# A change to a kernel

A Trainium2 kernel in Tile for eight cores. Each change is traced through the code before it is run; then its result is given, and at the end why.

## The inputs

From the reference program:

~~~python
kernel_name = 'mk_adj_resnorm_d2_adj_r2_e45fdf'
~~~

The reference program's inputs, by name, type and shape, before any split over the cores:

~~~text
x: bfloat16 [64, 128, 128]
adj: bfloat16 [64, 128, 128]
L0_gnn_widths: bfloat16 [20]
L0_gnn_offsets: bfloat16 [20]
L0_gnn_w_in2f: bfloat16 [128, 128]
L0_gnn_fw1: bfloat16 [20, 128]
L0_gnn_fb1: bfloat16 [128]
L0_gnn_fw2: bfloat16 [128, 128]
L0_gnn_fb2: bfloat16 [128]
L0_gnn_ow1: bfloat16 [128, 128]
L0_gnn_ob1: bfloat16 [128]
L0_gnn_ow2: bfloat16 [128, 128]
L0_gnn_ob2: bfloat16 [128]
L1_gnn_W: bfloat16 [128, 128]
L1_gnn_b: bfloat16 [128]
~~~

## The kernel

This version passes the check below. Parts that the changes do not touch are left out, as marked.

~~~python
import math
import concourse.bass as bass
import concourse.tile as tile
from concourse import mybir
from concourse.replica_groups import PhysicalAddress, get_dma_mask_from_physical, logical_to_physical_core_id
F32 = mybir.dt.float32
BF16 = mybir.dt.bfloat16
I16 = mybir.dt.int16
I32 = mybir.dt.int32
ACT = mybir.ActivationFunctionType
ALU = mybir.AluOpType
P = 128
B = 8
NS = 7
NO = 16
R = 20
LOG2 = math.log(2.0)
SQ = math.sqrt(math.pi) / 2
EPS = 1e-5
MAGIC = 1.5 * 2.0**23
CORES = [list(range(8))]
NC_ = 4
PE, AC, DV, PO = "pe", "act", "dve", "pool"
SLOTS = {"a": 1, "h": 2, "w": 2, "t": 4, "q": 1, "S": 3, "Z": 3}
HOP = {PE: 196, AC: 174, DV: 160, PO: 80}
class Plan:
    def __init__(self):
        self.ops, self.writers, self.tiles, self.rows, self.held = [], {}, {}, {}, {}
    def op(self, eng, cost, reads, writes, fn, tile=None, at=0, bias=0, row=None):
# ... lines 30 to 33 left out
        deps = [w for r in reads for w in self.writers.get(r, ())]
        deps += [w for r in writes for w in self.writers.get(r, ())]
        self.ops.append(dict(eng=eng, cost=cost, deps=sorted(set(deps)), fn=fn, at=at, tile=tile, bias=bias, prev=prev, keys=list(reads) + list(writes)))
# ... lines 37 to 40 left out
    def order(self):
        ops = self.ops
# ... lines 43 to 99 left out
def kernel(tc, ins, outs):
# ... lines 101 to 104 left out
    with tc.sbuf_pool(name="const", bufs=1) as cp, \
         tc.sbuf_pool(name="work", bufs=1) as wp, \
         tc.psum_pool(name="psum", bufs=1) as pp:
        def sb(name, shape, dt=BF16):
            return cp.tile(shape, dt, name=name)
# ... lines 110 to 112 left out
        prm = sb("prm", [R, P + 2])
        sp.dma_start(out=A[:, 0:4, :], in_=adj[:, 0:4, :])
        act.dma_start(out=A[:, 4:8, :], in_=adj[:, 4:8, :])
        sp.dma_start(out=prm[:, 0:P], in_=ins["L0_gnn_fw1"])
        sp.dma_start(out=prm[:, P:P + 1], in_=ins["L0_gnn_widths"].unsqueeze(1))
        sp.dma_start(out=prm[:, P + 1:P + 2], in_=ins["L0_gnn_offsets"].unsqueeze(1))
# ... lines 119 to 127 left out
        sp.dma_start(out=fb1[:], in_=ins["L0_gnn_fb1"].unsqueeze(1))
        sp.dma_start(out=fw2[:], in_=ins["L0_gnn_fw2"])
        sp.dma_start(out=rows[:, 0, :], in_=ins["L0_gnn_fb2"].unsqueeze(0))
        sp.dma_start(out=ow1[:], in_=ins["L0_gnn_ow1"])
        sp.dma_start(out=ob1[:], in_=ins["L0_gnn_ob1"].unsqueeze(1))
        sp.dma_start(out=ow2[:], in_=ins["L0_gnn_ow2"])
        sp.dma_start(out=rows[:, 1, :], in_=ins["L0_gnn_ob2"].unsqueeze(0))
        sp.dma_start(out=Wn[:], in_=ins["L1_gnn_W"])
        sp.dma_start(out=rows[:, 2, :], in_=ins["L1_gnn_b"].unsqueeze(0))
        ones = sb("ones", [P, P])
        avg = sb("avg", [P, P])
        ident = sb("ident", [P, P])
        halfpi = sb("halfpi", [P, 1], F32)
        zc = sb("zc", [P, 1], F32)
        epsc = sb("epsc", [P, 1], F32)
        mhalf = sb("mhalf", [P, 2], F32)
        nl = sb("nl", [P, 2, P])
# ... lines 145 to 151 stand in the diff
        KHI = K32[:].bitcast(BF16).rearrange("p (n t) -> p n t", t=2)
        c128 = sb("c128", [P, B, NS], I16)
        iotaS = sb("iotaS", [P, P, NS])
        tri = sb("tri", [P, P])
# ... lines 156 to 160 left out
        scl = sb("scl", [120, 1], F32)
        nbias = sb("nbias", [120, 1], F32)
        fw1_bd = sb("fw1_bd", [120, 6, P])
        AT = sb("AT", [P, B, P])
        ATf = AT[:].rearrange("p b i -> p (b i)")
# ... lines 166 to 169 left out
        dx = sb("dx", [P, 10, R, 6])
        sn = sb("sn", [P, 56], F32)
        YR = sb("YR", [P, B, 2, P])
        XT = sb("XT", [P, B, P])
        FT = sb("FT", [120, 10, P])
        fb1f = sb("fb1f", [P, 1], F32)
# ... lines 176 to 179 left out
        S0 = sb("S0", [P, 1])
        FB = sb("FB", [P, B, P])
        neg = sb("neg", [P, B, P])
        negc = sb("negc", [P, 1], F32)
# ... lines 184 to 194 stand in the diff
        OH = sb("OH", [P, B, P, NS])
        CW = sb("CW", [P, P])
        YC = sb("YC", [P, B, P])
        M = sb("M", [P, B, P])
# ... lines 199 to 209 left out
        ovc = sb("ovc", [P, 5], F32)
        ovb = sb("ovb", [P, 4])
        jrow = sb("jrow", [P, P], I16)
        OHJ = sb("OHJ", [P, B, P])
        ZO = sb("ZO", [P, P])
# ... lines 215 to 226 stand in the diff
        brow = sb("brow", [P, 2, P])
        rn = sb("rn", [P, B], F32)
        crow = sb("crow", [P, P])
        orow = sb("orow", [P, P])
        N = 2 * P
        EV = [sb(f"EV{c}", [P, 8, N]) for c in range(NC_)]
        AG = sb("AG", [P, NC_, N])
        ZW = sb("ZW", [P, P])
        ZT = sb("ZT", [P, P])
        T = {}
        pl = Plan()
        half = [pp.tile([P, 512], F32, name=f"half{k}") for k in range(2)]
        def ps(key, tag, shape=None, dt=F32):
# ... lines 240 to 245 left out
            T[key] = pp.tile(list(shape), dt, name=key.replace(".", "_"), tag=tag, bufs=SLOTS[tag])
            return T[key]
        def work(key, tag, shape, dt=BF16, bufs=4):
            T[key] = wp.tile(list(shape), dt, name=key.replace(".", "_"), tag=tag, bufs=SLOTS.get(tag, bufs))
# ... lines 250 to 252 left out
        def add(eng, cost, reads, writes, tile=None, at=0, bias=0, row=None):
            def deco(fn):
                pl.op(eng, cost, reads, writes, fn, tile, at, bias, row)
                return fn
            return deco
        def warm(t, n):
            for k in range(n):
                pe.matmul(t[:], lhsT=ones[:], rhs=ones[:].unsqueeze(1).to_broadcast([P, 4, P]), start=True, stop=True)
        for key, cost, fn in (
            ("ones", 141, lambda: dve.memset(ones[:], 1.0)),
            ("sel0", 385, lambda: dve.memset(sel6[:], 0.0)),
# ... lines 264 to 270 stand in the diff
            ("d80", 39, lambda: dve.memset(d8[:], 0.0)),
            ("FB", 335, lambda: dve.memset(FB[:], 0.0)),
            ("dr0", 39, lambda: dve.memset(dr[:], 0.0)),
        ):
            pl.op(DV, cost, [], [key], fn, bias=1e6 if key == "ones" else 0 if key in ("FB", "dr0") else 20000)
        for key, cost, fn in (
            ("ident", 238, lambda: pool.affine_select(out=ident[:], in_=ones[:], pattern=[[-1, P]], compare_op=ALU.is_equal,
# ... lines 278 to 286 left out
            ("tri", 238, lambda: pool.affine_select(out=tri[:], in_=ones[:], pattern=[[1, P]], compare_op=ALU.is_gt,
# ... lines 288 to 290 left out
            ("fb1f", 124, lambda: pool.tensor_copy(out=fb1f[:], in_=fb1[:])),
# ... lines 292 to 294 left out
        ):
            b = {"ident": 1e6, "K16": 9e5, "c128": 8e5, "iotaS": 7e5}.get(key, 0)
            pl.op(PO, cost, ["ones"], [key], fn, at={"fb1f": 6500, "ob1f": 9000}.get(key, 450), bias=b)
        @add(AC, 1283, [], ["sinld"], bias=1e6)
        def _():
            act.preload_act_table(ACT.Sin)
            act.dma_start(out=X[:], in_=ins["x"].rearrange("b i c -> i b c"))
        @add(DV, 131, ["ident"], ["selR"], bias=30000)
        def _():
            dve.tensor_copy(out=selR[:], in_=ident[0:R, 0:R].unsqueeze(2).to_broadcast([R, R, 6]))
        @add(DV, 131, ["ident", "sel0"], ["sel6"], bias=30000)
        def _():
            dve.tensor_copy(
                out=sel6[:].rearrange("p (a b) -> p a b", b=121)[:, :, 0:120].rearrange("p a (r u) -> p a r u", u=6)[:, :, :, 0],
                in_=ident[0:R, 0:R].unsqueeze(1).to_broadcast([R, 6, R]))
        ps("psw", "q")
        for h in range(2):
            @add(PE, 428 if h else 428 + 5 * 427, ["ident"] + (["psT"] if h else []), ["psT", f"psT{h}"], at=3600 if h else 650,
                 tile=("w", "psT") if h == 0 else None, bias=1e6)
            def _(h=h):
                if h == 0:
                    ps("psT", "w", (P, B, P), BF16)
                    warm(T["psw"], 5)
                for b in range(4 * h, 4 * h + 4):
                    pe.transpose(T["psT"][:, b, :], A[:, b, :], ident[:])
            @add(AC, 478, [f"psT{h}", "psT"], [f"AT{h}"], bias=1e6)
            def _(h=h):
                act.copy(out=AT[:, 4 * h:4 * h + 4, :], in_=T["psT"][:, 4 * h:4 * h + 4, :])
        for k in range(2):
            @add(PE, 330, ["sel6"], [f"psBD{k}"], at=4000, tile=("h", f"psBD{k}"))
            def _(k=k):
                t = ps(f"psBD{k}", "h")
                for u in range(3 * k, 3 * k + 3):
                    pe.matmul(t[0:120, (u % 3) * P:(u % 3 + 1) * P], lhsT=sel6[:, u * 120:(u + 1) * 120],
                              rhs=prm[:, 0:P], start=True, stop=True)
            @add(DV, 465, [f"psBD{k}"], [f"fw1{k}"])
            def _(k=k):
                dve.tensor_copy(out=fw1_bd[:, 3 * k:3 * k + 3, :].rearrange("p u g -> p (u g)"), in_=T[f"psBD{k}"][0:120, 0:3 * P])
        @add(PE, 350, ["AT0", "AT1", "selR", "ident"], ["psM"], at=5500, tile=("t", "psM"))
        def _():
            t = ps("psM", "t")
# ... lines 336 to 357 stand in the diff
                sl = slice(512 * h, 512 * h + 512)
                dve.scalar_tensor_tensor(out=KHI[:, sl, 1], in0=ATf[:, sl], scalar=5.0, in1=ATf[:, sl],
                                         op0=ALU.is_lt, op1=ALU.mult)
            @add(DV, 808, [f"K32{h}"], [f"K8{h}"])
            def _(h=h):
                for b in range(4 * h, 4 * h + 4):
                    dve.max(out=K8[:, b, :], in_=K32[:, b * P:(b + 1) * P])
        @add(DV, 98, ["K80", "K81", "d80"], ["d8"])
        def _():
            dve.tensor_scalar(out=d8[:, 0:56].rearrange("p (b s) -> p b s", s=NS), in0=K8h[:, :, 0:NS, 1], scalar1=0.0,
                              scalar2=None, op0=ALU.max)
        @add(DV, 381, ["d8"], ["dx"])
        def _():
            dve.tensor_copy(out=dx[:], in_=d8[:].rearrange("p (g u) -> p g u", u=6).unsqueeze(2).to_broadcast([P, 10, R, 6]))
        @add(AC, 1040, ["AT0", "AT1", "sinld", "halfpi"], ["SR"])
        def _():
            act.activation(YR[:, :, 1, :], AT[:], ACT.Sin, bias=halfpi[:], scale=-math.pi / 10)
        @add(AC, 233 + 1283, ["d8", "SR"], ["sn", "derf"], bias=1000)
        def _():
            act.activation(sn[:], d8[:, 0:56], ACT.Sin, bias=halfpi[:], scale=-math.pi / 10)
            act.preload_act_table(ACT.Derivative_Erf)
        for g, (g0, g1) in enumerate(((0, 4), (4, 8), (8, 10))):
            @add(PE, mm(128 * (g1 - g0)) + (427 * 3 if g == 0 else 0), ["dx", "ident"], [f"psD{g}"], tile=("h", f"psD{g}"))
            def _(g=g, g0=g0, g1=g1):
                t = ps(f"psD{g}", "h")
                if g == 0:
                    warm(t, 1)
                for q in range(g0, g1):
                    pe.matmul(t[0:120, (q - g0) * P:(q - g0 + 1) * P], lhsT=dx[:, q, :, :].rearrange("p r u -> p (r u)"),
                              rhs=ident[:], start=True, stop=True)
            @add(AC, 365 if g == 2 else 700, [f"psD{g}", "scl", "derf"], [f"FT{g}"] + ([] if g < 2 else []))
            def _(g=g, g0=g0, g1=g1):
                act.activation(FT[:, g0:g1, :].rearrange("p g n -> p (g n)"), T[f"psD{g}"][0:120, 0:(g1 - g0) * P],
                               ACT.Derivative_Erf, bias=nbias[:], scale=scl[:])
        @add(AC, 1283, ["FT0", "FT1", "FT2"], ["spld"])
        def _():
            act.preload_act_table(ACT.Softplus)
        @add(PE, 860, ["ident"], ["psX"], at=5500, tile=("w", "psX"))
        def _():
            t = ps("psX", "w", (P, B, P), BF16)
            for b in range(B):
                pe.transpose(t[:, b, :], X[:, b, :], ident[:])
        @add(AC, 904, ["psX"], ["XT"])
        def _():
            act.copy(out=XT[:], in_=T["psX"][:])
        for h in range(2):
            @add(PE, 428, ["XT"], [f"psY{h}"], at=6000, tile=("aw"[h], f"psY{h}"))
            def _(h=h):
                t = ps(f"psY{h}", "aw"[h])
                for b in range(4):
                    pe.matmul(t[:, b * P:(b + 1) * P], lhsT=XT[:, 4 * h + b, :], rhs=w_in[:], start=True, stop=True)
            @add(DV, 602, [f"psY{h}"], [f"Y{h}"])
            def _(h=h):
                dve.tensor_copy(out=YR[:, 4 * h:4 * h + 4, 0, :], in_=T[f"psY{h}"][:].rearrange("p (b f) -> p b f", f=P))
        @add(DV, 185, ["K80", "K81", "c128"], ["idx2"])
        def _():
            dve.tensor_tensor(out=idx2[:], in0=K8l[:, :, 0:NS, 0].unsqueeze(2).to_broadcast([P, B, 2, NS]),
                              in1=c128[:].unsqueeze(2).to_broadcast([P, B, 2, NS]), op=ALU.subtract)
# ... lines 416 to 424 left out
            def _(b=b):
                pool.tensor_tensor(out=YW[:, b, :, :], in0=YR[:, b, 0:1, :].to_broadcast([P, NS, P]),
                                   in1=w2[:, b, 0, :].unsqueeze(2).to_broadcast([P, NS, P]), op=ALU.mult)
# ... lines 428 to 433 left out
        for key, t, w, row, at in (("crow", crow, fw2, 0, 7500), ("orow", orow, ow2, 1, 9500)):
            @add(PE, 330, ["nl0", "nl1", "ones"], ["ps" + key], at=at, tile=("t", "ps" + key))
            def _(key=key, w=w, row=row):
                psC = ps("ps" + key, "t")
# ... lines 438 to 440 left out
            @add(AC, 158, ["ps" + key], [key + "h"])
            def _(key=key, t=t):
                act.copy(out=t[:], in_=T["ps" + key][:, 0:P])
            @add(DV, 202, [key + "h", "ps" + key], [key])
            def _(key=key, t=t):
                dve.tensor_tensor(out=t[64:128, :], in0=T["ps" + key][64:128, 0:P], in1=t[64:128, :], op=ALU.subtract)
        @add(PE, 60, ["fw10", "FT2"], ["psZ"], tile=("t", "psZ"))
        def _():
            pe.matmul(ps("psZ", "t")[:, 0:1], lhsT=fw1_bd[:, 2, :], rhs=FT[:, 9, 0:1], start=True, stop=True)
        @add(AC, 145, ["psZ", "spld", "fb1f"], ["S0"])
        def _():
            act.activation(S0[:], T["psZ"][:, 0:1], ACT.Softplus, bias=fb1f[:], scale=SQ)
        @add(PE, 115, ["S0", "crow", "avg"], ["psZ2"], tile=("t", "psZ2"))
        def _():
            t = ps("psZ2", "t")
            pe.matmul(t[:, 0:P], lhsT=avg[:], rhs=crow[:], start=True, stop=False)
            pe.matmul(t[:, 0:P], lhsT=S0[:, 0:1].to_broadcast([P, P]), rhs=fw2[:], start=False, stop=True)
        @add(AC, 158, ["psZ2"], ["CW"])
        def _():
            act.copy(out=CW[:], in_=T["psZ2"][:, 0:P])
        @add(DV, 602, ["CW", "Y0", "Y1"], ["YC"])
        def _():
            dve.tensor_tensor(out=YC[:], in0=YR[:, :, 0, :], in1=CW[:].unsqueeze(1).to_broadcast([P, B, P]), op=ALU.mult)
        @add(DV, 335, ["AT0", "AT1"], ["M"])
        def _():
            dve.tensor_scalar(out=M[:], in0=AT[:], scalar1=0.0, scalar2=None, op0=ALU.is_equal)
        span = [(u // 2, (0, 4) if u % 2 == 0 else (4, NS)) for u in range(2 * B)]
        for u, (b, (s0, s1)) in enumerate(span):
# ... lines 469 to 471 left out
            @add(PE, mm(n * P), ["fw10", "fw11"] + [f"FT{min(q // 24, 2)}" for q in qs], [f"pH{u}"], tile=("h", f"pH{u}"), row="pH")
            def _(u=u, qs=qs):
                t = ps(f"pH{u}", "h")
                for k, q in enumerate(qs):
                    pe.matmul(t[:, k * P:(k + 1) * P], lhsT=fw1_bd[:, q % 6, :], rhs=FT[:, q // 6, :], start=True, stop=True)
            @add(AC, 145 + 106 * n, [f"pH{u}", "fb1f", "spld"], [f"S{u}"], tile=("S", f"S{u}"), row="S")
            def _(u=u, n=n):
                t = work(f"S{u}", "S", [P, 512])
                act.activation(t[:, 0:n * P], T[f"pH{u}"][:, 0:n * P], ACT.Softplus, bias=fb1f[:], scale=SQ)
            @add(PE, mm(2 * n * P), [f"S{u}", "crow", "avg"], [f"pW{u}"], tile=("w", f"pW{u}"), row="pW")
            def _(u=u, n=n):
                t = ps(f"pW{u}", "w")
                pe.matmul(t[:, 0:n * P], lhsT=avg[:], rhs=crow[:].unsqueeze(1).to_broadcast([P, n, P]), start=True, stop=False)
                for s in range(n):
                    pe.matmul(t[:, s * P:(s + 1) * P], lhsT=T[f"S{u}"][:, s * P:(s + 1) * P], rhs=fw2[:], start=False,
                              stop=(s == n - 1))
            @add(DV, 69 + 134 * n, [f"pW{u}", f"YW{b}"], [f"Z{u}"], tile=("Z", f"Z{u}"), row="Z")
            def _(u=u, b=b, n=n, s0=s0, s1=s1):
                t = work(f"Z{u}", "Z", [P, 4, P])
                dve.tensor_tensor(out=t[:, 0:n, :], in0=T[f"pW{u}"][:, 0:n * P].rearrange("p (s f) -> p s f", f=P),
                                  in1=YW[:, b, s0:s1, :], op=ALU.mult)
            @add(PE, mm(n * P) + (115 if u % 4 == 3 else 0), [f"Z{u}", f"OH{b}"] + (["YC", "M"] if u % 4 == 3 else []), [f"psA{c}"],
                 tile=("a", f"psA{c}") if u % 4 == 0 else None, row="psA")
            def _(u=u, b=b, c=c, k=k, n=n, s0=s0):
                if u % 4 == 0:
                    ps(f"psA{c}", "a")
                t = T[f"psA{c}"]
                for s in range(n):
                    pe.matmul(t[:, k * P:(k + 1) * P], lhsT=T[f"Z{u}"][:, s, :], rhs=OH[:, b, :, s0 + s],
                              start=(u % 4 == 0 and s == 0), stop=False)
                if u % 4 == 3:
                    for kk in range(2):
# ... lines 504 to 510 stand in the diff
            @add(DV, 263, [f"K8{b // 4}"], ["KO"])
            def _(b=b):
                dve.scalar_tensor_tensor(out=KO[:, b, :], in0=K32[:, b * P:(b + 1) * P], scalar=K8[:, b, 7:8],
                                         in1=K32[:, b * P:(b + 1) * P], op0=ALU.is_lt, op1=ALU.mult)
        for d in range(len(pl.ops) - B, len(pl.ops)):
            pl.ops[d]["deps"] = [x for x in pl.ops[d]["deps"] if x < len(pl.ops) - B]
        @add(DV, 77, ["K80", "K81"], ["O8a"])
        def _():
            dve.max(out=O8[:, 0:8], in_=K8[:, :, 7])
        @add(DV, 1135, ["KO"], ["O8b"])
        def _():
            dve.max(out=O8[:, 8:16], in_=KO[:].rearrange("p b i -> p (b i)"))
        for k, o8 in enumerate(("O8a", "O8b")):
            @add(DV, 77, [o8], [f"ov{k}"])
            def _(k=k):
                dve.tensor_scalar(out=ov[:, 8 * k:8 * k + 8], in0=OHI[:, 8 * k:8 * k + 8, 1], scalar1=0.0, scalar2=0.0,
                                  op0=ALU.is_gt, op1=ALU.add, accum_out=cnt[:, k:k + 1])
        @add(DV, 70, ["ov0", "ov1"], ["cntb"])
        def _():
            dve.tensor_copy(out=cntb[:], in_=cnt[:])
        @add(DV, 77, ["ov0", "ov1"], ["big0"])
        def _():
            dve.tensor_scalar(out=big[:].rearrange("p k s -> p (k s)"), in0=ov[:], scalar1=-1000.0, scalar2=1000.0,
                              op0=ALU.mult, op1=ALU.add)
# ... lines 535 to 546 stand in the diff
        @add(PE, 60, ["cntb", "ffb", "ones"], ["psFl"], tile=("t", "psFl"))
        def _():
            t = ps("psFl", "t")
            for k, v in enumerate((cntb[:, 0:1], cntb[:, 1:2], ffb[:])):
                pe.matmul(t[:, 0:1], lhsT=ones[:], rhs=v, start=(k == 0), stop=(k == 2))
        @add(DV, 77, ["psFl"], ["nf"])
        def _():
            dve.tensor_scalar(out=nf[:], in0=T["psFl"][:, 0:1], scalar1=-1.0, scalar2=None, op0=ALU.is_lt)
        @add(DV, 77, ["psFl"], ["flag"])
        def _():
            dve.tensor_scalar(out=flag[:], in0=T["psFl"][:, 0:1], scalar1=-1.0, scalar2=None, op0=ALU.is_gt)
        def dense():
# ... lines 559 to 600 stand in the diff
            pe.matmul(psS[:, 0:1], lhsT=tri[:], rhs=cntb[:, 0:1], start=True, stop=False)
            pe.matmul(psS[:, 0:1], lhsT=tri[:], rhs=cntb[:, 1:2], start=False, stop=False)
            pe.matmul(psS[:, 1:2], lhsT=tri[:], rhs=cntb[:, 0:1], start=False, stop=False)
            pe.matmul(psS[:, 1:2], lhsT=tri[:], rhs=cntb[:, 1:2], start=False, stop=False)
            pe.matmul(psS[:, 1:2], lhsT=ident[:], rhs=cntb[:, 0:1], start=False, stop=True)
        @add(DV, 85, ["psS", "big"], ["posb"])
        def _():
            dve.tensor_tensor(out=posb[:].rearrange("p (k s) -> p k s", s=8),
                              in0=T["psS"][:, 0:2].unsqueeze(2).to_broadcast([P, 2, 8]), in1=big[:], op=ALU.add)
        @add(DV, 1135, ["posb", "iotaO"], ["PS"])
        def _():
            dve.tensor_tensor(out=PS[:], in0=iotaO[:], in1=posb[:].unsqueeze(1).to_broadcast([P, P, NO]), op=ALU.is_equal)
        @add(DV, 77, ["O8a", "O8b"], ["cb"])
        def _():
            dve.tensor_single_scalar(out=cb[:], in_=O16[:, :, 0], scalar=896, op=ALU.bitwise_and)
        @add(DV, 77, ["O8a", "O8b"], ["vals0"])
        def _():
            dve.tensor_copy(out=vals[:, :, 0], in_=OHI[:, :, 1])
        @add(DV, 77, ["cb"], ["vals2"])
        def _():
            dve.tensor_copy(out=vals[:, :, 2], in_=cb[:])
        @add(DV, 85, ["cb"], ["vals1"])
        def _():
            dve.tensor_tensor(out=vals[:, :, 1], in0=O16[:, :, 0], in1=cb[:], op=ALU.subtract)
        @add(PE, 920, ["PS", "vals0", "vals1", "vals2", "vals3"], ["psV"], tile=("t", "psV"))
        def _():
            t = ps("psV", "t")
            for s in range(NO):
                pe.matmul(t[:, 0:4], lhsT=PS[:, :, s], rhs=vals[:, s, :], start=(s == 0), stop=(s == NO - 1))
        @add(DV, 69, ["psV"], ["ovc"])
        def _():
            dve.tensor_copy(out=ovc[:, 0:4], in_=T["psV"][:, 0:4])
# ... lines 633 to 651 stand in the diff
            pe.matmul(t[:, 0:P], lhsT=ovb[:, 2:3].to_broadcast([P, P]), rhs=ident[:], start=True, stop=False)
            pe.matmul(t[:, 0:P], lhsT=ovb[:, 3:4].to_broadcast([P, P]), rhs=ident[:], start=False, stop=True)
        @add(DV, 198, ["psJ"], ["jrow"])
        def _():
            dve.tensor_copy(out=jrow[:], in_=T["psJ"][:, 0:P])
        @add(DV, 602, ["jrow", "jcolx"], ["OHJ"])
        def _():
            dve.tensor_tensor(out=OHJ[:], in0=jcolx[:], in1=jrow[:].unsqueeze(1).to_broadcast([P, B, P]), op=ALU.is_equal)
        @add(PE, 900, ["OHJ", "Y0", "Y1", "SR"], ["psG"], tile=("t", "psG"))
        def _():
            t = ps("psG", "t")
            for b in range(B):
                pe.matmul(t[:, 0:2 * P], lhsT=OHJ[:, b, :], rhs=YR[:, b, :, :].rearrange("p t f -> p (t f)"),
                          start=(b == 0), stop=(b == B - 1))
        @add(AC, 158, ["psG"], ["YG"])
        def _():
            act.copy(out=YG[:], in_=T["psG"][:, 0:P])
        @add(DV, 263, ["psG", "iota", "ovc"], ["wov0"])
        def _():
            dve.scalar_tensor_tensor(out=sg[:], in0=iota[:, 0:P], scalar=ovc[:, 1:2], in1=T["psG"][:, P:2 * P],
                                     op0=ALU.is_equal, op1=ALU.mult, accum_out=wov[:])
        @add(DV, 70, ["wov0"], ["wov"])
        def _():
            dve.tensor_tensor(out=wov[:], in0=wov[:], in1=wov[:], op=ALU.mult)
# ... lines 676 to 693 stand in the diff
            pe.matmul(t[:, 0:P], lhsT=avg[:], rhs=crow[:], start=True, stop=False)
            pe.matmul(t[:, 0:P], lhsT=So[:], rhs=fw2[:], start=False, stop=True)
        @add(DV, 202, ["pWo", "YG"], ["ZO"])
        def _():
            dve.tensor_tensor(out=ZO[:], in0=T["pWo"][:, 0:P], in1=YG[:], op=ALU.mult)
        @add(PE, 60, ["ZO"], ["psZT"], tile=("t", "psZT"))
        def _():
            pe.transpose(ps("psZT", "t", (P, P), BF16), ZO[:], ident[:])
        @add(AC, 158, ["psZT"], ["ZT"])
        def _():
            act.copy(out=ZT[:], in_=T["psZT"])
        @add(PE, 60, ["ZT"], ["psZW"], at=9500, tile=("t", "psZW"))
        def _():
            pe.matmul(ps("psZW", "t")[:, 0:P], lhsT=ZT[:], rhs=ow1[:], start=True, stop=True)
        @add(AC, 158, ["psZW", "nf"], ["ZW"])
        def _():
            act.activation(ZW[:], T["psZW"][:, 0:P], ACT.Copy, scale=nf[:])
        @add(PO, 1849, ["rn", "ident"], ["DG"])
        def _():
            pool.tensor_tensor(out=DG[:], in0=ident[:].unsqueeze(1).to_broadcast([P, B, P]),
                               in1=rn[:].unsqueeze(2).to_broadcast([P, B, P]), op=ALU.mult)
        for h in range(4):
            @add(PE, mm(256), ["DG"], [f"psN{h}"], tile=("t", f"psN{h}"))
            def _(h=h):
                t = ps(f"psN{h}", "t")
                for b in range(2):
                    pe.matmul(t[:, b * P:(b + 1) * P], lhsT=A[:, 2 * h + b, :], rhs=DG[:, 2 * h + b, :], start=True, stop=True)
            @add(AC, 264, [f"psN{h}"], [f"AN{h}"])
            def _(h=h):
                act.copy(out=AN[:, 2 * h:2 * h + 2, :].rearrange("p b f -> p (b f)"), in_=T[f"psN{h}"])
        @add(PE, 120, ["ident", "ones"], ["psWT"], at=11000, tile=("t", "psWT"))
        def _():
            pe.transpose(ps("psWT", "t", (P, P), BF16), Wn[:], ident[:])
        @add(AC, 316, ["psWT"], ["WT2"])
        def _():
            act.copy(out=WT2[:, 0, :], in_=T["psWT"])
            act.activation(WT2[:, 1, :], T["psWT"], ACT.Copy, scale=0.01)
        @add(PE, 60, ["ones"], ["psB"], at=11000, tile=("t", "psB"))
        def _():
            pe.matmul(ps("psB", "t")[:, 0:P], lhsT=ones[0:1, :], rhs=rows[:, 2, :], start=True, stop=True)
        @add(AC, 316, ["psB"], ["brow"])
        def _():
            act.activation(brow[:, 0, :], T["psB"][:, 0:P], ACT.Copy, scale=0.5)
            act.activation(brow[:, 1, :], T["psB"][:, 0:P], ACT.Copy, scale=0.005)
# ... lines 738 to 758 left out
                def _():
                    rs = work(key + ".rs", "rs", [P, 2], F32)
                    act.activation(rs[:], T[key + ".mv"][:, :, 1], ACT.Sqrt, bias=epsc[:], scale=1.0)
# ... lines 762 to 781 left out
        for c in range(NC_):
# ... lines 783 to 791 left out
            def _(c=c):
                t = work(f"S2.{c}", "S2", [P, N])
                act.activation(t[:], T[f"ps2.{c}"][:, 0:N], ACT.Softplus, bias=ob1f[:], scale=1.0)
# ... lines 795 to 807 left out
            @add(PE, mm(N), [f"X1.{c}", f"AN{c}"], [f"psG1.{c}"], tile=(tg, f"psG1.{c}"))
            def _(c=c, lo=lo, tg=tg):
                t = ps(f"psG1.{c}", tg)
                for b in range(2):
                    pe.matmul(t[:, b * P:(b + 1) * P], lhsT=T[f"X1.{c}"][:, b, :], rhs=AN[:, lo + b, :], start=True, stop=True)
            @add(AC, 264, [f"psG1.{c}"], [f"G1.{c}"])
            def _(c=c):
                act.copy(out=work(f"G1.{c}", "G1", [P, N])[:], in_=T[f"psG1.{c}"][:, 0:N])
            @add(PE, 3 * mm(N), [f"G1.{c}", "WT2", "brow", "avg"], [f"psO.{c}", f"psOd.{c}"], tile=(tg, f"psO.{c}"))
            def _(c=c, tg=tg):
                t = ps(f"psO.{c}", tg)
                pe.matmul(t[:, 0:N], lhsT=avg[:], rhs=brow[:, 0:1, :].to_broadcast([P, 2, P]), start=True, stop=False)
# ... lines 820 to 823 left out
            @add(AC, 264, [f"psO.{c}"], [f"U.{c}"])
            def _(c=c):
                act.activation(work(f"U.{c}", "U", [P, N])[:], T[f"psO.{c}"][:, 0:N], ACT.Relu, scale=0.99)
            @add(PE, 5 * mm(N), [f"G1.{c}", f"X1.{c}", "WT2", "brow", "avg", f"psOd.{c}"], [f"psQ.{c}"], tile=("qhwa"[c], f"psQ.{c}"))
            def _(c=c, tw=tw):
                t = ps(f"psQ.{c}", "qhwa"[c])
                pe.matmul(t[:, 0:N], lhsT=avg[:], rhs=brow[:, 1:2, :].to_broadcast([P, 2, P]), start=True, stop=False)
                for b in range(2):
                    for q in range(2):
                        pe.matmul(t[64 * b:64 * b + 64, q * P:(q + 1) * P], lhsT=ident[:, q:P:2], rhs=T[f"X1.{c}"][:, b, :],
# ... lines 834 to 838 left out
            @add(PE, mm(N), [f"U.{c}", "ident"], [f"psQ.{c}"])
            def _(c=c):
                pe.matmul(T[f"psQ.{c}"][:, 0:N], lhsT=ident[:], rhs=T[f"U.{c}"][:], start=False, stop=True)
            def src2(c=c):
                return [T[f"psQ.{c}"][:, q * P:(q + 1) * P] for q in range(2)]
            def dst2(c=c):
                return EV[c][:, 0, :].rearrange("p (t f) -> p t f", f=P)
            norm(f"psQ.{c}", src2, dst2, False)
            apply(f"psQ.{c}", f"OUT.{c}", src2, dst2, c)
# ... lines 848 to 853 stand in the diff
        def send(c):
            for arm in tc.SwitchCoreId([EN.Pool, EN.SP]):
                rank = arm.logical % 8
                node = dict(node_id=arm.node_id_4)
# ... lines 858 to 863 left out
                else:
                    cc.wait_entry_barrier(synchronizes=[EV[c][:, 1:8, :]])
                    cc.wait_inc(cc.sems[c], sum(m.bit_count() for m in masks[1:]), acquire=[EV[c][:, 1:8, :]])
# ... lines 867 to 876 stand in the diff
~~~

## The check

Each version is built for the chip and then run in the instruction-level simulator with its race detector on. The run must end, and the outputs must be finite and agree with the reference within bounds. A version can fail by a data race, a semaphore race, a deadlock, NaN or inf, wrong values, a read of memory that it has not written, or a refusal by the build. The simulator fills memory that was never written with NaN and refuses most reads of bytes that still belong to an earlier tile. Tile gives a tile its slot at its first write; tiles of one tag take their slots in the order in which the code first writes them, while other ready work may be reordered; a deadlock over slots is found when the kernel is built.

## Change 1, to the kernel above

~~~diff
--- before.py
+++ after.py
@@ -145,7 +145,6 @@
         sel6 = sb("sel6", [R, 6 * 121])
         selR = sb("selR", [R, R, 6])
         d8 = sb("d8", [P, 60])
-        einv = sb("einv", [P, R], F32)
         hi = float(-0.69140625)
         K32 = sb("K32", [P, B * P], F32)
         K16 = K32[:].bitcast(I16).rearrange("p (n t) -> p n t", t=2)
@@ -184,11 +183,12 @@
         ffb = sb("ffb", [P, 1])
         nf = sb("nf", [P, 1], F32)
         flag = sb("flag", [P, 1], I32)
-        dr = sb("dr", [P, 66])
-        dxr = sb("dxr", [P, 11, R, 6])
-        FTr = sb("FTr", [120, 11, P])
-        wr = sb("wr", [P, 64], F32)
-        kr = sb("kr", [P, 64], F32)
+        dr = sb("dr", [P, 6])
+        dxr = sb("dxr", [P, R, 6])
+        yr = sb("yr", [P, P])
+        FTr = sb("FTr", [120, P])
+        wr = sb("wr", [P, 4], F32)
+        kr = sb("kr", [P, 4], F32)
         Sr = sb("Sr", [P, 512])
         Zr = sb("Zr", [P, 4, P])
         YW = sb("YW", [P, B, NS, P])
@@ -215,12 +215,9 @@
         OHI2 = sb("OHI2", [P, B * P])
         wov = sb("wov", [P, 1], F32)
         sg = sb("sg", [P, P])
-        dxo = sb("dxo", [P, R], F32)
-        FOT = sb("FOT", [P, R])
-        FO = sb("FO", [R, P])
+        FO = sb("FO", [120, P])
         So = sb("So", [P, P])
         YG = sb("YG", [P, P])
-        ro = sb("ro", [P, 2, R], F32)
         AN = sb("AN", [P, B, P])
         DG = sb("DG", [P, B, P])
         WT2 = sb("WT2", [P, 2, P])
@@ -264,7 +261,6 @@
             ("halfpi", 8, lambda: dve.memset(halfpi[:], math.pi / 2)),
             ("epsc", 8, lambda: dve.memset(epsc[:], EPS)),
             ("mhalf", 9, lambda: dve.memset(mhalf[:], -0.5)),
-            ("einv", 28, lambda: dve.memset(einv[:], math.exp(-1.0))),
             ("nl0", 141, lambda: dve.memset(nl[:, 0, :], hi)),
             ("nl1", 141, lambda: dve.memset(nl[:, 1, :], -LOG2 - hi)),
             ("avg", 141, lambda: dve.memset(avg[:], 1.0 / 64)),
@@ -336,22 +332,16 @@
             for b in range(B):
                 pe.matmul(t[:, b:b + 1], lhsT=AT[:, b, :], rhs=ones[:, 0:1], start=True, stop=True)
             pe.matmul(t[0:120, 8:10], lhsT=selR[:].rearrange("p r u -> p (r u)"), rhs=prm[:, P:P + 2], start=True, stop=True)
-            for k in range(2):
-                pe.matmul(t[:, 10 + k * R:10 + (k + 1) * R], lhsT=prm[:, P + k:P + k + 1].to_broadcast([R, P]),
-                          rhs=ident[0:R, 0:R], start=True, stop=True)
         @add(DV, 460, ["psM"], ["scl"])
         def _():
             t = T["psM"]
             dve.reciprocal(scl[:], t[0:120, 8:9])
             dve.tensor_scalar(out=scl[:], in0=scl[:], scalar1=math.sqrt(0.5), scalar2=None, op0=ALU.mult)
             dve.scalar_tensor_tensor(out=nbias[:], in0=t[0:120, 9:10], scalar=-1.0, in1=scl[:], op0=ALU.mult, op1=ALU.mult)
-        @add(DV, 500, ["psM"], ["ro", "rn"])
+        @add(DV, 80, ["psM"], ["rn"])
         def _():
             t = T["psM"]
-            dve.reciprocal(ro[:, 0, :], t[:, 10:10 + R])
             dve.reciprocal(rn[:], t[:, 0:B])
-            dve.tensor_copy(out=ro[:, 1, :], in_=t[:, 10 + R:10 + 2 * R])
-            dve.tensor_scalar(out=ro[:, 0, :], in0=ro[:, 0, :], scalar1=math.sqrt(0.5), scalar2=None, op0=ALU.mult)
         for h in range(2):
             @add(DV, 602, [f"AT{h}", "K16"], [f"K32{h}"])
             def _(h=h):
@@ -504,7 +494,7 @@
                         pe.matmul(t[:, kk * P:(kk + 1) * P], lhsT=YC[:, 2 * c + kk, :], rhs=M[:, 2 * c + kk, :], start=False,
                                   stop=(kk == 1))
             if u % 4 == 3:
-                @add(AC, 264, [f"psA{c}", "nf"], [f"AG{c}"])
+                @add(AC, 264, [f"psA{c}"], [f"AG{c}"])
                 def _(c=c):
                     act.activation(AG[:, c, :], T[f"psA{c}"][:, 0:N], ACT.Copy, scale=nf[:])
         for b in range(B):
@@ -535,12 +525,17 @@
         @add(DV, 85, ["big0", "iota8"], ["big"])
         def _():
             dve.tensor_tensor(out=big[:], in0=big[:], in1=iota8[:], op=ALU.add)
-        @add(DV, 335, ["AT0", "AT1"], ["negc"])
-        def _():
-            dve.tensor_scalar(out=neg[:], in0=AT[:], scalar1=0.0, scalar2=0.0, op0=ALU.is_lt, op1=ALU.add, accum_out=negc[:])
-        @add(DV, 77, ["negc"], ["negm"])
-        def _():
-            dve.tensor_scalar(out=negc[:], in0=negc[:], scalar1=0.5, scalar2=1024.0, op0=ALU.is_gt, op1=ALU.mult)
+        @add(PO, 4090, ["AT0", "AT1"], ["negc"], bias=8000)
+        def _():
+            pool.tensor_scalar(out=neg[:], in0=AT[:], scalar1=0.0, scalar2=0.0, op0=ALU.is_lt, op1=ALU.add)
+        @add(PE, 400, ["negc", "ones"], ["psNg"], tile=("t", "psNg"))
+        def _():
+            t = ps("psNg", "t")
+            for b in range(B):
+                pe.matmul(t[:, 0:1], lhsT=neg[:, b, :], rhs=ones[:, 0:1], start=(b == 0), stop=(b == B - 1))
+        @add(DV, 77, ["psNg"], ["negm"])
+        def _():
+            dve.tensor_scalar(out=negc[:], in0=T["psNg"][:, 0:1], scalar1=0.5, scalar2=1024.0, op0=ALU.is_gt, op1=ALU.mult)
         @add(DV, 77, ["negm", "ov1"], ["ffb"])
         def _():
             dve.scalar_tensor_tensor(out=ffb[:], in0=ov[:, 15:16], scalar=1024.0, in1=negc[:], op0=ALU.mult, op1=ALU.add)
@@ -559,42 +554,36 @@
             q = T["psw"]
             rv = nc.values_load(flag[0:1, 0:1], min_val=0, max_val=1)
             with tc.If(rv != 0):
-                with tc.For_i(0, 16, 1) as r:
-                    dve.tensor_copy(out=dr[:, 0:64].rearrange("p (b s) -> p b s", s=8), in_=AT[:, :, bass.ds(r * 8, 8)])
-                    dve.tensor_copy(out=dxr[:], in_=dr[:].rearrange("p (g u) -> p g u", u=6).unsqueeze(2).to_broadcast([P, 11, R, 6]))
-                    dve.tensor_scalar(out=kr[:], in0=dr[:, 0:64], scalar1=0.1, scalar2=MAGIC, op0=ALU.mult, op1=ALU.add)
-                    dve.tensor_scalar(out=kr[:], in0=kr[:], scalar1=MAGIC, scalar2=None, op0=ALU.subtract)
-                    dve.scalar_tensor_tensor(out=wr[:], in0=kr[:], scalar=-10.0, in1=dr[:, 0:64], op0=ALU.mult, op1=ALU.add)
-                    dve.tensor_scalar(out=wr[:], in0=wr[:], scalar1=-5.0, scalar2=5.0, op0=ALU.max, op1=ALU.min)
-                    dve.tensor_scalar(out=kr[:], in0=wr[:], scalar1=-1.0, scalar2=None, op0=ALU.mult)
-                    dve.tensor_tensor(out=wr[:], in0=wr[:], in1=kr[:], op=ALU.max)
-                    act.preload_act_table(ACT.Sin)
-                    act.activation(wr[:], wr[:], ACT.Sin, bias=halfpi[:], scale=-math.pi / 10)
-                    dve.scalar_tensor_tensor(out=kr[:], in0=dr[:, 0:64], scalar=5.0, in1=wr[:], op0=ALU.is_lt, op1=ALU.mult)
-                    dve.tensor_tensor(out=wr[:], in0=kr[:], in1=wr[:], op=ALU.mult)
-                    act.preload_act_table(ACT.Derivative_Erf)
-                    for g in range(0, 11, 4):
-                        n = min(4, 11 - g)
-                        for k in range(n):
-                            pe.matmul(q[0:120, k * P:(k + 1) * P], lhsT=dxr[:, g + k, :, :].rearrange("p r u -> p (r u)"),
-                                      rhs=ident[:], start=True, stop=True)
-                        act.activation(FTr[:, g:g + n, :].rearrange("p g n -> p (g n)"), q[0:120, 0:n * P], ACT.Derivative_Erf,
-                                       bias=nbias[:], scale=scl[:])
-                    act.preload_act_table(ACT.Softplus)
-                    for g in range(16):
+                with tc.For_i(0, B, 1) as b:
+                    with tc.For_i(0, P, 4) as i:
+                        dve.tensor_copy(out=dr[:, 0:4].unsqueeze(1), in_=AT[:, bass.ds(b, 1), bass.ds(i, 4)])
+                        dve.tensor_copy(out=yr[:].unsqueeze(1), in_=YR[:, bass.ds(b, 1), 0, :])
+                        dve.tensor_copy(out=dxr[:], in_=dr[:].unsqueeze(1).to_broadcast([P, R, 6]))
+                        dve.tensor_scalar(out=kr[:], in0=dr[:, 0:4], scalar1=0.1, scalar2=MAGIC, op0=ALU.mult, op1=ALU.add)
+                        dve.tensor_scalar(out=kr[:], in0=kr[:], scalar1=MAGIC, scalar2=None, op0=ALU.subtract)
+                        dve.scalar_tensor_tensor(out=wr[:], in0=kr[:], scalar=-10.0, in1=dr[:, 0:4], op0=ALU.mult, op1=ALU.add)
+                        dve.tensor_scalar(out=wr[:], in0=wr[:], scalar1=-5.0, scalar2=5.0, op0=ALU.max, op1=ALU.min)
+                        dve.scalar_tensor_tensor(out=wr[:], in0=wr[:], scalar=-1.0, in1=wr[:], op0=ALU.mult, op1=ALU.max)
+                        act.preload_act_table(ACT.Sin)
+                        act.activation(wr[:], wr[:], ACT.Sin, bias=halfpi[:], scale=-math.pi / 10)
+                        dve.scalar_tensor_tensor(out=kr[:], in0=dr[:, 0:4], scalar=5.0, in1=wr[:], op0=ALU.is_lt, op1=ALU.mult)
+                        dve.tensor_tensor(out=wr[:], in0=kr[:], in1=wr[:], op=ALU.mult)
+                        act.preload_act_table(ACT.Derivative_Erf)
+                        pe.matmul(q[0:120, 0:P], lhsT=dxr[:].rearrange("p r u -> p (r u)"), rhs=ident[:], start=True, stop=True)
+                        act.activation(FTr[:], q[0:120, 0:P], ACT.Derivative_Erf, bias=nbias[:], scale=scl[:])
+                        act.preload_act_table(ACT.Softplus)
                         for k in range(4):
-                            pe.matmul(q[:, k * P:(k + 1) * P], lhsT=fw1_bd[:, (4 * g + k) % 6, :], rhs=FTr[:, (4 * g + k) // 6, :],
-                                      start=True, stop=True)
+                            pe.matmul(q[:, k * P:(k + 1) * P], lhsT=fw1_bd[:, k, :], rhs=FTr[:], start=True, stop=True)
                         act.activation(Sr[:], q[:], ACT.Softplus, bias=fb1f[:], scale=SQ)
                         pe.matmul(q[:], lhsT=avg[:], rhs=crow[:].unsqueeze(1).to_broadcast([P, 4, P]), start=True, stop=False)
                         for k in range(4):
                             pe.matmul(q[:, k * P:(k + 1) * P], lhsT=Sr[:, k * P:(k + 1) * P], rhs=fw2[:], start=False, stop=(k == 3))
                         for k in range(4):
-                            dve.scalar_tensor_tensor(out=Zr[:, k, :], in0=q[:, k * P:(k + 1) * P], scalar=wr[:, 4 * g + k:4 * g + k + 1],
-                                                     in1=YR[:, g // 2, 0, :], op0=ALU.mult, op1=ALU.mult)
+                            dve.scalar_tensor_tensor(out=Zr[:, k, :], in0=q[:, k * P:(k + 1) * P], scalar=wr[:, k:k + 1],
+                                                     in1=yr[:], op0=ALU.mult, op1=ALU.mult)
                         for k in range(4):
                             pe.matmul(q[:, k:k + 1], lhsT=Zr[:, k, :], rhs=ones[:, 0:1], start=True, stop=True)
-                        dve.tensor_copy(out=FB[:, g // 2, bass.ds(r * 8 + 4 * (g % 2), 4)], in_=q[:, 0:4])
+                        dve.tensor_copy(out=FB[:, bass.ds(b, 1), bass.ds(i, 4)], in_=q[:, 0:4].unsqueeze(1))
         @add(PE, 130, ["cntb", "tri", "ident"], ["psS"], tile=("t", "psS"))
         def _():
             psS = ps("psS", "t")
@@ -633,19 +622,9 @@
         @add(DV, 69, ["psV"], ["ovb"])
         def _():
             dve.tensor_copy(out=ovb[:], in_=T["psV"][:, 0:4])
-        @add(DV, 150, ["ovc", "ro"], ["dxo0"])
-        def _():
-            dve.scalar_tensor_tensor(out=dxo[:], in0=ro[:, 1, :], scalar=ovc[:, 0:1], in1=ro[:, 0, :], op0=ALU.subtract,
-                                     op1=ALU.mult)
-        @add(DV, 90, ["dxo0"], ["dxo"])
-        def _():
-            dve.tensor_tensor(out=dxo[:], in0=dxo[:], in1=dxo[:], op=ALU.mult)
         @add(DV, 70, ["ovc"], ["ovc4"])
         def _():
             dve.tensor_tensor(out=ovc[:, 4:5], in0=ovc[:, 1:2], in1=ovc[:, 2:3], op=ALU.add)
-        @add(PO, 3529, ["dxo", "einv"], ["FOT"])
-        def _():
-            pool.tensor_tensor(out=FOT[:], in0=einv[:], in1=dxo[:], op=ALU.pow)
         @add(PE, 115, ["ovb", "ident"], ["psJ"], tile=("t", "psJ"))
         def _():
             t = ps("psJ", "t")
@@ -676,18 +655,20 @@
         @add(DV, 456, ["wov", "ovc4"], ["OHI2"])
         def _():
             dve.tensor_scalar(out=OHI2[:], in0=iota[:], scalar1=ovc[:, 4:5], scalar2=wov[:], op0=ALU.is_equal, op1=ALU.mult)
-        @add(PE, 60, ["FOT", "ident"], ["psF"], tile=("t", "psF"))
-        def _():
-            pe.transpose(ps("psF", "t", (P, P), BF16)[0:R, :], FOT[:], ident[:])
-        @add(DV, 131, ["psF"], ["FO"])
-        def _():
-            dve.tensor_copy(out=FO[:], in_=T["psF"][0:R, :])
+        @add(PE, 60, ["ovb", "ident"], ["psF"], tile=("t", "psF"))
+        def _():
+            pe.matmul(ps("psF", "t")[0:120, 0:P], lhsT=ovb[:, 0:1].to_broadcast([P, 120]), rhs=ident[:], start=True, stop=True)
+        @add(AC, 2 * 1283 + 264, ["psF", "spld", "scl"], ["FO"])
+        def _():
+            act.preload_act_table(ACT.Derivative_Erf)
+            act.activation(FO[:], T["psF"][0:120, 0:P], ACT.Derivative_Erf, bias=nbias[:], scale=scl[:])
+            act.preload_act_table(ACT.Softplus)
         @add(PE, 60, ["FO"], ["pHo"], tile=("t", "pHo"))
         def _():
-            pe.matmul(ps("pHo", "t")[:, 0:P], lhsT=prm[:, 0:P], rhs=FO[:], start=True, stop=True)
-        @add(AC, 251, ["pHo", "spld"], ["So"])
-        def _():
-            act.activation(So[:], T["pHo"][:, 0:P], ACT.Softplus, bias=fb1f[:], scale=1.0)
+            pe.matmul(ps("pHo", "t")[:, 0:P], lhsT=fw1_bd[:, 0, :], rhs=FO[:], start=True, stop=True)
+        @add(AC, 251, ["pHo", "spld", "fb1f"], ["So"])
+        def _():
+            act.activation(So[:], T["pHo"][:, 0:P], ACT.Softplus, bias=fb1f[:], scale=SQ)
         @add(PE, 115, ["So", "crow"], ["pWo"], tile=("t", "pWo"))
         def _():
             t = ps("pWo", "t")
@@ -848,6 +829,8 @@
             @add(PO, 100, [f"OUT.{c}"], [f"EV.{c}"], row="EV")
             def _(c=c):
                 send(c)
+        gate = next(o for o in pl.ops if "Z2" in o["keys"])
+        gate["deps"] += [n for k in ("flag", "nf", "FB", "dr0") for n in pl.writers[k]]
         EN = mybir.EngineType
         ov_ = out.rearrange("(r c b) (h t) f -> c (b h) r (t f)", c=NC_, b=2, t=2)
         cc = None
@@ -867,10 +850,8 @@
                     sp.dma_start(out=ov_[c], in_=EV[c][:])
         with tc.manual_schedule(engines={EN.PE, EN.Activation, EN.DVE, EN.Pool}):
             with tc.collective(replica_groups=CORES, shared_outs=[e[:] for e in EV], sems=NC_) as cc:
-                checked = False
                 for _, o in pl.order():
-                    if not checked and any(k.startswith("ps2.") for k in o["keys"]):
-                        checked = True
+                    if "Z2" in o["keys"]:
                         dense()
                     T["slot"] = o.get("slot")
                     o["fn"]()
~~~

### Trace

1. The diff in order.
 - `einv`, `dxo`, `FOT`, `ro` and the psM columns from 10 on go.
 - `dr` becomes [P,6], `dxr` [P,R,6], `FTr` [120,P], `wr`/`kr` [P,4], `FO` [120,P]; `yr` [P,P] is new.
 - `rn` keeps its reciprocal.
 - AG loses its "nf" key.
 - `neg` moves to Pool, with new PSUM tile psNg (tag t) summed on PE.
 - The dense body becomes two nested loops with one group of four per trip.
 - The overflow features use Derivative_Erf; psF, pHo and So change.
 - A gate adds dependencies to the first op holding "Z2".
 - `dense()` is emitted at "Z2" instead of the first "ps2." key, without the `checked` guard.

2. Does the dense path matter? `flag` is `psFl > -1.0`. The counts and `ffb` are nonnegative, so flag is 1 and `nf` (`< -1.0`) is 0. The dense block therefore always executes, AG and ZW are scaled to zero, and FB must be right.

3. Dense shapes. At b=0, i=0: `dr[:, 0:4].unsqueeze(1)` is [P,1,4] and so is `AT[:, bass.ds(b, 1), bass.ds(i, 4)]`. The middle trip b=4, i=64 reads columns 64..67; the last, b=7, i=124, reads 124..127, inside P. `yr[:].unsqueeze(1)` and `YR[:, bass.ds(b, 1), 0, :]` are both [P,1,P]. The final copy has [P,1,4] on both sides. The inner loop has 32 trips, so 256 trips cover all 1024 (b,i) columns of FB.

4. Who writes `dr[:, 4:6]`? The "dr0" memset covers `dr[:]`, now six columns, and the gate names "dr0". The loop writes only 0:4, so columns 4 and 5 stay zero and dxr is fully defined.

5. Does the feature layout match the weights? `dxr` flattens to r*6+u with value dr[u]. In sel6 the flat position a*121+6r is block a, column 6r+a, so `fw1_bd[:, k, :]` has fw1[r] at row 6r+k. Using `fw1_bd[:, k, :]` for k=0..3 picks u=k from FTr. Rows for other u meet zero weights. The mapping is right.

6. Window arithmetic. kr becomes round(d/10) by MAGIC in fp32; wr = d-10k, clipped to ±5. The STT `scalar=-1.0, op0=mult, op1=max` gives max(-w,w), the absolute value the two removed lines gave. Sin with halfpi and -pi/10 gives the cosine; kr masks d<5; kr*wr is the masked square. The values equal the old form.

7. PSUM q within a trip: distances at 0:128 of 120 partitions, read into FTr; then four H matmuls, Sr, the accumulation group, Zr, and columns 0..3. The avg matmul starts the whole 512 columns and four matmuls add to it with start=False. No other group is open in that bank. Zr reads q with one PSUM tensor, and `yr` and wr are in SBUF. Reads and later writes are on one tile, so Tile orders them.

8. `if "Z2" in o["keys"]` with no guard: which ops hold that key? The DV op u=2 has keys pW2, YW1, Z2; the PE op u=2 has Z2, OH1, psA0. "psZ2" is a different list member. So dense is emitted twice. Is a second execution harmful? It reads the same AT, YR, weights and flag, and rewrites FB with the same values. psA0 is open in tag a, while q is psw in tag q. Z2's tile is not touched. The second copy costs time and changes no value.

9. Are all dense inputs written by the first emission? The gate adds flag, nf, FB, dr0. pW2 brings S2, hence fw10, fw11, the FT tiles (scl, sn, halfpi), crow, avg, fb1f and spld. AT follows from K8. YR is read for b up to 7, and Y1 writes b 4..7, but "Y1" is not named in the gate. psY1 is in tag w, two slots, and precedes the pW tiles in code; pW0, pW1 and pW2 come after it. With tag order psT, psX, psY1, pW0, pW1, pW2, pW1 likely takes the slot under psY1, after its reader Y1. The slot picking of `order` is in left-out lines, but a start time of 6000 leaves Y1 likely ahead. The printed lines point to Y1 first.

10. Cycle through the gate? Flag's chain is psFl, cntb, ffb, negm, psNg, negc, ov, O8, KO, K8. None needs Z2 or a psA. The gate's new dependencies have higher op indices than the gate; the body of `order` is left out, so nothing is concluded from that. Slots: psNg and psFl take tag t. Of the printed t tiles only psZW's reader waits for nf, leaving three of four slots. The stalled pipeline holds h, w, S and a, which the flag chain does not use.

11. AG without "nf": AG0 reads psA0, whose u=2 matmul needs Z2, which now depends on nf. Later c follow the "psA" row. The scale operand is written earlier.

12. negc. Pool reads AT and writes neg in SBUF, legal since no PSUM is involved. PE sums `neg[:, b, :]` over b with start at b=0 and stop at 7, one group in psNg. DVE writes negc whole before ffb reads it. The count is per i instead of per j, but psFl sums all partitions.

13. Overflow path: psF[m,n] is ovb[n,0] on 120 partitions; FO applies scl/nbias; pHo uses `fw1_bd[:, 0, :]`, with So scaled by SQ. pHo names only FO, not fw10. FO waits for the long ovb chain and for spld, while fw10 starts near 4000, so it is emitted earlier; a rearranged plan is the only exposure.

14. Activation tables: FO loads Derivative_Erf and returns to Softplus within one op, after spld. Dense also ends on Softplus, which S3 and later need. The Trainium skill's ScalarE page says a function missing from the active set gives wrong results without a fault; both new switches restore the set.

15. Removed names: einv, ro, dxo and FOT have no printed reader left.

16. Weighing: the duplicate emission is idempotent; Y1 ahead of dense is the riskiest access, made likely but not forced by psY1's place in tag w before pW1. The forecast is a pass, with residual doubt over the left-out ordering code.

Verdict before the run: it passes the check (chance of passing: 70 in 100).

### Result

The version passed the check.

## Why change 1 passed

A near version read memory that it had not written, or went out of bounds:

~~~text
concourse.bass_interp.WorkerFailure: Worker process crashed during simulation: 1 (exit code 1), 2 (exit code 1), 3 (exit code 1), 4 (exit code 1), 5 (exit code 1), 6 (exit code 1), 7 (exit code 1), 8 (exit code 1)
Worker 1 raised RuntimeError: Attempt to read data for sbuf tensor flag_170 (id: 57) accessed memory that's uninitialized
(The other workers' errors are in this exception's `raised`, and on stderr.)
~~~

From that version to this one:

~~~diff
--- before.py
+++ after.py
@@ -476,5 +476,5 @@
                     pe.matmul(t[:, s * P:(s + 1) * P], lhsT=T[f"S{u}"][:, s * P:(s + 1) * P], rhs=fw2[:], start=False,
                               stop=(s == n - 1))
-            @add(DV, 69 + 134 * n, [f"pW{u}", f"YW{b}"] + (["flag", "nf", "FB", "dr0"] if u == 2 else []), [f"Z{u}"], tile=("Z", f"Z{u}"), row="Z")
+            @add(DV, 69 + 134 * n, [f"pW{u}", f"YW{b}"], [f"Z{u}"], tile=("Z", f"Z{u}"), row="Z")
             def _(u=u, b=b, n=n, s0=s0, s1=s1):
                 t = work(f"Z{u}", "Z", [P, 4, P])
@@ -495,5 +495,5 @@
                                   stop=(kk == 1))
             if u % 4 == 3:
-                @add(AC, 264, [f"psA{c}", "nf"], [f"AG{c}"])
+                @add(AC, 264, [f"psA{c}"], [f"AG{c}"])
                 def _(c=c):
                     act.activation(AG[:, c, :], T[f"psA{c}"][:, 0:N], ACT.Copy, scale=nf[:])
@@ -830,4 +830,6 @@
             def _(c=c):
                 send(c)
+        gate = next(o for o in pl.ops if "Z2" in o["keys"])
+        gate["deps"] += [n for k in ("flag", "nf", "FB", "dr0") for n in pl.writers[k]]
         EN = mybir.EngineType
         ov_ = out.rearrange("(r c b) (h t) f -> c (b h) r (t f)", c=NC_, b=2, t=2)
~~~

The riskiest point is `dense()`. It is not an operation of the plan: the loop over `pl.order()` calls it just before an operation holding "Z2". Its `values_load(flag[0:1, 0:1])` is therefore safe only if the operation that writes `flag` is ordered ahead of that one.

The rule comes from the code. `pl.op` resolves names when it is called, with `self.writers.get(r, ())`, and an unknown name silently gives no dependency. The near version put "flag" and "nf" in the reads of Z2, but those writers are added further down, after `psFl`. Both names resolved to nothing, the plan could place Z2 first, and the run reported `flag_170` as uninitialized. Its "nf" key on AG was empty for the same reason, so dropping it removes no edge.

This version adds the edges after those writers exist: `gate["deps"] += [n for k in ("flag", "nf", "FB", "dr0") for n in pl.writers[k]]`. `pl.writers[k]` would raise on a missing name, since `__init__` makes `self.writers` a plain `{}`. `next(...)` picks the DV operation that writes Z2, which is also where `dense()` is first emitted. AG0 is covered through psA0, which needs Z2. The body of `order` is left out, but the pass agrees with it honouring forward edges.

On a chip. No chip run of this version is shown, and a pass in the simulator leaves that open.

The trace in hindsight. The forecast was right. Steps 9 and 11 rely on the gate's edges, which is the deciding point, but no step noticed that a name listed before its writer is added gives no edge, so the reason the gate stands at the end was missed.

Step 10 is false at "The gate's new dependencies have higher op indices than the gate": FB and dr0 are memsets added near the start, with lower indices; only flag and nf are higher.

Step 9 (Y1 before `dense()`), the no-cycle part of step 10 and the fw10 order in step 13 rested on the left-out ordering code. The pass settles them for this plan, and shows that the double emission in step 8 does no harm here.

To carry over. When a hand-written planner resolves dependency names as each operation is added, check that every named writer is added earlier, or that the edge is attached afterwards, especially for code emitted beside the plan that reads a buffer itself.
